# A change to a kernel

A Trainium2 kernel in raw Bass. Each change is traced through the code before it is run; then its result is given, and at the end why.

## The inputs

The reference program's inputs, by name, type and shape:

~~~text
x: float32 [1, 256, 512]
ctx_2048: float32 [1, 4096, 512]
L0_xattn_wq: float32 [512, 512]
L0_xattn_bq: float32 [512]
L0_xattn_wkv: float32 [1024, 512]
L0_xattn_bkv: float32 [1024]
L0_xattn_wp: float32 [512, 512]
L0_xattn_bp: float32 [512]
L0_attn_weight_qkv: float32 [3072, 512]
L0_attn_weight_proj: float32 [512, 2048]
L0_ffn_w_gate_up: float32 [4096, 512]
L0_ffn_w_down: float32 [512, 2048]
~~~

## The kernel

This version passes the check below. Parts that the changes do not touch are left out, as marked.

~~~python
from contextlib import ExitStack
import numpy as np
import concourse.bass as bass
from concourse import mybir
F32 = mybir.dt.float32
F32R = mybir.dt.float32r
BF16 = mybir.dt.bfloat16
ALU = mybir.AluOpType
ACT = mybir.ActivationFunctionType
AX = mybir.AxisListType
P = 128
N = 256
NT = N // P
D = 512
KT = D // P
M = 4096
H = 16
DH = D // H
HPG = P // DH
SPLIT_ROWS = 3 * DH
OT_ROWS = 64 + DH + 1
MAX_ROWS = 2
MT = M // P
CHUNKS = MT // 4
# ... lines 25 to 32 left out
QMAX = 127.0
QMIN_SCALE = 1e-8
EPS = 1e-5
CTX0 = 2
NCTX = M // D
SK = CTX0 + NCTX
SV = SK + 1
SQ0 = SK + 2
# ... lines 41 to 43 left out
class Order:
    def __init__(self, eng, sem):
        self.eng, self.sem, self.base, self.n, self.start = eng, sem, 0, 0, 0
    def step(self, instruction):
        instruction.then_inc(self.sem, 1)
        self.n += 1
        self.eng.wait_ge(self.sem, self.base + self.n)
# ... lines 51 to 57 left out
def wait(eng, sem, value):
    if positive(value):
        eng.wait_ge(sem, value)
def perceiver(nc, x_in, stream, wq_in, wp_in, bias_cols, bias_rows, out):
    with ExitStack() as ctx:
        def sem(name):
            return ctx.enter_context(nc.semaphore(name))
        def sb(name, shape, dt, scope=None):
            return (scope or ctx).enter_context(nc.sbuf_tensor(name, shape, dt))
        kh_dram = nc.dram_tensor("kh_scratch", [D, M], F32, kind="Internal").ap()
        kl_dram = nc.dram_tensor("kl_scratch", [D, M], F32, kind="Internal").ap()
        qh_dram = nc.dram_tensor("qh_scratch", [D, N], F32, kind="Internal").ap()
        ql_dram = nc.dram_tensor("ql_scratch", [D, N], F32, kind="Internal").ap()
        f_ring = [sb(f"f_ring{i}", [P, KT, D], F32) for i in range(2)]
        h_ring = [sb(f"h_ring{i}", [P, KT, D], F32R) for i in range(2)]
        l_ring = [sb(f"l_ring{i}", [P, KT, D], F32R) for i in range(2)]
        x_cur = sb("x_cur", [P, NT, D], F32)
        x_hat = sb("x_hat", [P, NT, D], F32)
# ... lines 76 to 82 stand in the diff
        tok_t = sb("tok_t", [P, KT, N], BF16)
        ident = sb("ident", [P, P], F32)
        ident_b = sb("ident_b", [P, P], BF16)
# ... lines 86 to 94 left out
        m_part = sb("m_part", [P, CHUNKS, NT], F32)
# ... lines 96 to 99 left out
        s_bias = sb("s_bias", [P, 2, NT], F32)
        s_sum = sb("s_sum", [P, 2, NT], F32)
# ... lines 102 to 129 stand in the diff
            h_ring.append(sb("h_ring2", [P, KT, D], F32R, cd))
            l_ring.append(sb("l_ring2", [P, KT, D], F32R, cd))
# ... lines 132 to 151 left out
                ht_h = sb("ht_h", [P, KT, N], F32R, d)
                ht_l = sb("ht_l", [P, KT, N], F32R, d)
# ... lines 154 to 164 stand in the diff
        dve_order_b, dve_order_c, dve_order_d = sem("dve_order_b"), sem("dve_order_c"), sem("dve_order_d")
        var_ready, rstd_ready = sem("var_ready"), sem("rstd_ready")
        quant_ready, tr_done, tr_evac = sem("quant_ready"), sem("tr_done"), sem("tr_evac")
        diag_ready, row_done, row_evac = sem("diag_ready"), sem("row_done"), sem("row_evac")
        q_done, qh_ready, ql_ready = sem("q_done"), sem("qh_ready"), sem("ql_ready")
        q_stored = sem("q_stored")
# ... lines 171 to 179 stand in the diff
        s_done, exp_done, pv_done = sem("s_done"), sem("exp_done"), sem("pv_done")
        vh_ready, ot_evac, merge_done, o_done = sem("vh_ready"), sem("ot_evac"), sem("merge_done"), sem("o_done")
# ... lines 182 to 192 left out
        down_done, down_added, out_stored = sem("down_done"), sem("down_added"), sem("out_stored")
        block = ctx.enter_context(nc.Block())
# ... lines 195 to 215 stand in the diff
            return nc.tensor.matmul(out_ap, ll, rh, start=False, stop=stop)
        def layer_norm(dve, order, nth):
            for t in range(NT):
                order.step(nc.vector.bn_stats(stats[:, t, :], x_cur[:, t, :]))
            for t in range(NT):
                order.step(nc.vector.bn_aggr(mean_var[:, t, :], stats[:, t, :]))
            nc.vector.tensor_scalar_add(var_eps[:], mean_var[:, :, 1], EPS).then_inc(var_ready, 1)
            dve.wait_ge(rstd_ready, nth)
            order.step(nc.vector.tensor_scalar(x_hat[:, 0, :], x_cur[:, 0, :], mean_var[:, 0, 0:1],
                                               rstd[:, 0:1], ALU.subtract, ALU.mult))
            return nc.vector.tensor_scalar(x_hat[:, 1, :], x_cur[:, 1, :], mean_var[:, 1, 0:1],
                                           rstd[:, 1:2], ALU.subtract, ALU.mult)
# ... lines 228 to 236 left out
        def quantize_tokens(order, values):
            quantize(order, values[:], amax[:], tok_s[:], tok_inv[:], NT)
            nc.vector.tensor_scalar_max(tok_q[:], values[:], -QMAX).then_inc(quant_ready, 1)
        def transpose_tokens():
            to = bank(4).bitcast(BF16).rearrange("p (k n) -> p k n", k=KT)
# ... lines 242 to 248 left out
        def is_last_unit(u):
            return isinstance(u, int) and u == FF_UNITS - 1
        def needs_third(u):
# ... lines 252 to 262 stand in the diff
            def store_q():
                for g in range(KT):
                    sp.wait_ge(qh_ready, g + 1)
# ... lines 266 to 320 stand in the diff
                    load(sp, 2 * i + SK + 4 + k, k)
            sp.wait_ge(o_done, NT * H)
            load(sp, FF0, 2)
            for s in (FF0 + 1, FF0 + 2):
                sp.wait_ge(l_ready, s - 2)
                load(sp, s, slot(s))
            with sp.Fori(1, FF_UNITS) as u:
                for k, which in enumerate((2, 0, 1)):
                    sp.wait_ge(l_ready, 3 * u + FF0 + k - 2)
                    load(sp, 3 * u + FF0 + k, which)
            for t in range(NT):
                sp.wait_ge(down_added, t + 1)
                sp.dma_start(out[t * P:(t + 1) * P, :], x_cur[:, t, :]).then_inc(out_stored, 16)
            sp.wait_ge(out_stored, 16 * NT)
        @block.gpsimd
        def _(pool):
# ... lines 337 to 340 left out
            nc.gpsimd.memset(ones[:], 1.0).then_inc(consts_ready, 1)
# ... lines 342 to 344 left out
            for first in (0, 64):
                order.step(nc.gpsimd.affine_select(out=pick[:], in_=pick[:], compare_op=ALU.not_equal, fill=1.0,
# ... lines 347 to 363 stand in the diff
            pool.wait_ge(o_done, NT * H)
            order.step(nc.gpsimd.memset(mask[:], 0.0))
# ... lines 366 to 370 left out
            def copy_group(g):
                wait(pool, av_done, 4 * g)
                nc.gpsimd.tensor_copy(vg_h[:], vs_h[:, :, bass.ts(g, HD)].bitcast(F32)).then_inc(vg_ready, 1)
                nc.gpsimd.tensor_copy(vg_l[:], vs_l[:, :, bass.ts(g, HD)].bitcast(F32)).then_inc(vg_ready, 1)
            def low_part(s, w):
                pool.wait_ge(h_ready, s + 1)
                nc.gpsimd.tensor_tensor(l_ring[w][:], f_ring[w][:], h_ring[w][:].bitcast(F32),
                                        ALU.subtract).then_inc(l_ready, 1)
# ... lines 379 to 384 left out
            low_part(FF0 + 1, 0)
            pool.wait_ge(var_ready, 3)
# ... lines 387 to 401 stand in the diff
                    per = KT // len(banks)
                    nc.scalar.copy(to[:, per * i:per * (i + 1), :].rearrange("p k n -> p (k n)"),
# ... lines 404 to 437 stand in the diff
            def exponentials(h, first=False):
                for c in range(CHUNKS):
                    if c == 1 and not first:
                        evacuate_output(h - 1)
                    act.wait_ge(s_done, 8 * h + c + 1)
                    wait(act, pv_done, 8 * h + c - 3)
# ... lines 444 to 451 stand in the diff
                for u in range(2):
                    act.wait_ge(xt_done, 2 * nth + u + 1)
                    nc.scalar.copy(xt_h[:, 2 * u:2 * u + 2, :].rearrange("p k n -> p (k n)"),
# ... lines 455 to 458 left out
            for u in range(2):
                act.wait_ge(lin_done, 1 + u)
                nc.scalar.copy(flat(kt_h[:, 2 * u:2 * u + 2, :]), bank(4 + u)).then_inc(linh_ready, 1)
# ... lines 462 to 475 left out
            def group(g):
                more = not is_last(g)
                def transposed_high(j):
                    act.wait_ge(pt_done, 4 * g + j + 1)
                    wait(act, av_done, 4 * g + j - 1)
                    nc.scalar.copy(flat(pt_h[:, j % 2]), bank(2)).then_inc(pth_ready, 1)
                def output_high(j):
                    act.wait_ge(av_done, 4 * g + j + 1)
# ... lines 484 to 490 stand in the diff
                        ins.then_inc(h_ready, 1)
                def next_query(u):
                    act.wait_ge(lin_done, 2 * g + 7 + u)
                    act.wait_ge(sc_done, 4 * g + 2 * u + 2)
                    nc.scalar.copy(flat(qt_h[:, 2 * u:2 * u + 2, :]), bank(4 + u)).then_inc(linh_ready, 1)
# ... lines 496 to 498 left out
                wait(act, pp_done, NT * g)
# ... lines 500 to 559 left out
            unit(FF_UNITS - 1)
# ... lines 561 to 582 stand in the diff
                for o in range(KT):
                    nc.vector.tensor_scalar(diag[:, o, :], ident[:], wp_s[:, o:o + 1], None,
                                            ALU.mult).then_inc(diag_ready, 1)
                dve.wait_ge(row_done, 1)
                for t in range(NT):
                    nc.vector.tensor_scalar(diag[:, t, :], ident[:], tok_s[:, t:t + 1], None,
                                            ALU.mult).then_inc(diag_ready, 1)
            def split_queries():
                dve.wait_ge(row_evac, 2)
                for g in range(KT):
# ... lines 593 to 634 stand in the diff
                                                   op=ALU.max, negate=True))
                order.step(nc.vector.tensor_copy(neg_hl[:, :, 0].bitcast(F32R), neg_m[:]))
                nc.vector.tensor_tensor(neg_hl[:, :, 1], neg_m[:], neg_hl[:, :, 0],
                                        ALU.subtract).then_inc(negm_ready, 1)
                dve.wait_ge(mrow_done, h + 1)
                nc.vector.tensor_copy(q_stack[p][SPLIT_ROWS:SPLIT_ROWS + MAX_ROWS, :],
                                      bank(7)[SPLIT_ROWS:SPLIT_ROWS + MAX_ROWS, 0:N]).then_inc(mrow_ready, 1)
            def normalize_output(h):
                dve.wait_ge(merge_done, h + 1)
                order.step(nc.vector.reciprocal(r_den[:], bank(7).rearrange("p (t c) -> p t c", c=64)[:, 0:NT, DH]))
# ... lines 645 to 655 stand in the diff
                chunk_maxima(h + 1, 0, 7)
# ... lines 657 to 659 left out
            with dve.Fori(0, H // 2 - 1) as i:
                order.enter(4, i, 6)
# ... lines 662 to 667 stand in the diff
            for t in range(NT):
                order.step(nc.vector.tensor_tensor(o_all[:, t, :], o_all[:, t, :], bv_row[:], ALU.add))
# ... lines 670 to 675 left out
            layer_norm(dve, order, 2).then_inc(xhat_ready, 1)
            def flat(ap):
                return ap.rearrange("p a n -> p (a n)")
            def low_of(to, whole, high_part, done):
                nc.vector.tensor_tensor(to, whole, high_part.bitcast(F32), ALU.subtract).then_inc(done, 1)
# ... lines 681 to 754 left out
            before = order.n
# ... lines 756 to 794 left out
            for t in range(NT):
                dve.wait_ge(down_done, NT * (FF_UNITS - 1) + t + 1)
                nc.vector.tensor_tensor(x_cur[:, t, :], x_cur[:, t, :], bank(4 + t), ALU.add).then_inc(down_added, 1)
        @block.tensor
        def _(pe):
            def at128(t):
                return slice(t * P, (t + 1) * P)
# ... lines 802 to 824 stand in the diff
                pe.wait_ge(diag_ready, KT + NT)
                nc.tensor.matmul(bank(6)[:, 0:N], ones[:], diag[:, 0:NT, :].rearrange("p a n -> p (a n)"),
                                 start=True, stop=True).then_inc(row_done, 1)
                pe.wait_ge(tr_evac, 5)
                for g in range(KT):
                    to = bank(7 if g < 2 else 4)[:, (g % 2) * N:(g % 2 + 1) * N]
                    for kt in range(KT):
                        last = nc.tensor.matmul(to, wq_t[:, kt, at128(g)], tok_t[:, kt, :], start=kt == 0,
# ... lines 833 to 873 stand in the diff
                for t in range(NT):
                    last = nc.tensor.matmul(bank(7)[SPLIT_ROWS:SPLIT_ROWS + MAX_ROWS, at128(t)], neg_hl[:, t, :],
# ... lines 876 to 883 left out
            def scores(h, p, loads, c):
                if c == 0:
                    pe.wait_ge(mrow_ready, h + 1)
                    pe.wait_ge(qs_loaded[p], 48 * loads)
                wait(pe, exp_done, 8 * h + c - 1)
                for k in range(4):
                    last = nc.tensor.matmul(ps[:, 2 * (c % 2) + k // 2, (k % 2) * N:(k % 2 + 1) * N],
                                            k_stack[p][0:SPLIT_ROWS + MAX_ROWS, at128(4 * c + k)],
                                            q_stack[p][0:SPLIT_ROWS + MAX_ROWS, :], start=True, stop=True)
                last.then_inc(s_done, 1)
            def values(h, p, c, half):
                if half == 0:
                    pe.wait_ge(exp_done, 8 * h + c + 1)
                    if c == 0:
                        pe.wait_ge(vh_ready, h + 1)
                        wait(pe, ot_evac, h)
# ... lines 900 to 905 left out
            MAX_TILES = (2, 3, 3, 3, 3, 2, 0, 0)
            def head(h, p, loads, next_loads, first=False):
# ... lines 908 to 913 left out
                for c in range(CHUNKS):
                    scores(h, p, loads, c)
                    before = sum(MAX_TILES[:c])
# ... lines 917 to 921 left out
                    for half in range(2):
                        if c > 0:
                            values(h, p, c - 1, half)
# ... lines 925 to 933 stand in the diff
                head(2 * i + 1, 1, i + 1, i + 2)
# ... lines 935 to 938 left out
            pe.wait_ge(o_done, NT * (H - 1))
            merge(H - 1)
            pe.wait_ge(quant_ready, 2)
            transpose_tokens().then_inc(tr_done, 1)
# ... lines 943 to 987 left out
            def group(g):
                first, more = isinstance(g, int) and g == 0, not is_last(g)
# ... lines 990 to 1136 left out
~~~

## The check

Each version is built for the chip and then run in the instruction-level simulator with its race detector on. The run must end, and the outputs must be finite and agree with the reference within bounds. A version can fail by a data race, a semaphore race, a deadlock, NaN or inf, wrong values, a read of memory that it has not written, or a refusal by the build. The simulator fills memory that was never written with NaN and refuses most reads of bytes that still belong to an earlier tile.

## Change 1, to the kernel above

~~~diff
--- before.py
+++ after.py
@@ -76,7 +76,6 @@
         o_all = sb("o_all", [P, NT, D], F32)
         biases = sb("biases", [P, 2 * KT], F32)
         bv_row = sb("bv_row", [P, D], F32)
-        bp_row = sb("bp_row", [P, D], F32)
         swp_row = sb("swp_row", [P, D], F32)
         wp_t = sb("wp_t", [P, KT, D], BF16)
         tok_q = sb("tok_q", [P, NT, D], BF16)
@@ -102,28 +101,34 @@
         s_inv = sb("s_inv", [P, 2, NT], F32)
         with ExitStack() as ab:
             v_all = sb("v_all", [P, H, MT, DH], F32, ab)
+            with ExitStack() as prep:
+                w_raw = sb("w_raw", [P, 2, D], F32, prep)
+                w_q = [sb(f"w_q{i}", [P, KT, D], BF16, prep) for i in range(2)]
+                wq_t = sb("wq_t", [P, KT, D], BF16, prep)
+                ones = sb("ones", [P, P], F32, prep)
+                diag = sb("diag", [P, KT, P], F32, prep)
+                sx_row = sb("sx_row", [P, N], F32, prep)
+                w_amax = sb("w_amax", [P, KT], F32, prep)
+                w_inv = sb("w_inv", [P, KT], F32, prep)
+                wq_s = sb("wq_s", [P, KT], F32, prep)
+                wp_s = sb("wp_s", [P, KT], F32, prep)
+            k_stack = [sb("k_stack0", [P, M], F32R, ab)]
+            q_max = [sb("q_max0", [P, N], F32R, ab)]
+            q_stack = [sb("q_stack0", [P, N], F32R, ab)]
+            v_head = [sb("v_head0", [P, MT, DH + 1], F32, ab)]
             with ExitStack() as a:
-                wkv_h = [sb(f"wkv_h{i}", [P, KT, D], F32R, a) for i in range(2)]
-                wkv_l = [sb(f"wkv_l{i}", [P, KT, D], F32R, a) for i in range(2)]
+                wkv_h, wkv_l = [], []
+                for i in range(2):
+                    wkv_h.append(sb(f"wkv_h{i}", [P, KT, D], F32R, a))
+                    wkv_l.append(sb(f"wkv_l{i}", [P, KT, D], F32R, a))
                 kh_buf = sb("kh_buf", [P, KT, D], F32R, a)
                 kl_buf = sb("kl_buf", [P, KT, D], F32R, a)
-                w_raw = sb("w_raw", [P, 2, D], F32, a)
-                w_q = sb("w_q", [P, KT, D], BF16, a)
-                wq_t = sb("wq_t", [P, KT, D], BF16, a)
-                ones = sb("ones", [P, P], F32, a)
-                diag = sb("diag", [P, KT, P], F32, a)
-                sx_row = sb("sx_row", [P, N], F32, a)
-                q_f = sb("q_f", [P, N], F32, a)
-                w_amax = sb("w_amax", [P, KT], F32, a)
-                w_inv = sb("w_inv", [P, KT], F32, a)
-                wq_s = sb("wq_s", [P, KT], F32, a)
-                wp_s = sb("wp_s", [P, KT], F32, a)
             with ExitStack() as b:
-                k_stack = [sb(f"k_stack{i}", [P, M], F32R, b) for i in range(2)]
+                k_stack.append(sb("k_stack1", [P, M], F32R, b))
                 p_ring = sb("p_ring", [P, 4, CW], F32, b)
-                v_head = [sb(f"v_head{i}", [P, MT, DH + 1], F32, b) for i in range(2)]
-                q_max = [sb(f"q_max{i}", [P, N], F32R, b) for i in range(2)]
-                q_stack = [sb(f"q_stack{i}", [P, N], F32R, b) for i in range(2)]
+                v_head.append(sb("v_head1", [P, MT, DH + 1], F32, b))
+                q_max.append(sb("q_max1", [P, N], F32R, b))
+                q_stack.append(sb("q_stack1", [P, N], F32R, b))
                 o_t = sb("o_t", [P, N], F32, b)
         with ExitStack() as cd:
             f_ring.append(sb("f_ring2", [P, KT, D], F32, cd))
@@ -154,11 +159,18 @@
         ps = ctx.enter_context(nc.psum_tensor("ps", [P, 8, 512], F32))
         def bank(i):
             return ps[:, i, :]
+        wkv_raw = v_all[:].rearrange("p h m d -> p (h m d)")[:, 0:2 * KT * D].rearrange(
+            "p (w k n) -> p w k n", w=2, k=KT)
+        bp_row = swp_row
+        q_f = diag[:, 0:NT, :].rearrange("p t n -> p (t n)")
         qh_buf = x_hat[:].rearrange("p t (g n) -> p (t g) n", n=N)
         ql_buf = o_all[:].rearrange("p t (g n) -> p (t g) n", n=N)
         f_loaded = [sem(f"f_loaded{i}") for i in range(3)]
         h_ready, l_ready = sem("h_ready"), sem("l_ready")
+        piece_loaded = [sem(f"piece_loaded{kt}") for kt in range(KT)]
+        piece_h, piece_l, wv_loaded = sem("piece_h"), sem("piece_l"), sem("wv_loaded")
         x_loaded, rows_loaded, w_loaded = sem("x_loaded"), sem("rows_loaded"), [sem("w_loaded0"), sem("w_loaded1")]
+        biases_loaded = sem("biases_loaded")
         w_used = sem("w_used")
         consts_ready = sem("consts_ready")
         pool_order, dve_order = sem("pool_order"), sem("dve_order")
@@ -171,9 +183,10 @@
         v_done, v_evac = sem("v_done"), sem("v_evac")
         k_done, kh_evac, kl_evac = sem("k_done"), sem("kh_evac"), sem("kl_evac")
         k_stored = [sem(f"k_stored{g}") for g in range(KT)]
-        ks_loaded = [[sem(f"ks_loaded{i}_{q}") for q in range(4)] for i in range(2)]
+        ks_loaded = [[sem(f"ks_loaded{i}_{half}") for half in range(2)] for i in range(2)]
         qm_loaded = [sem(f"qm_loaded{i}") for i in range(2)]
         qs_loaded = [sem(f"qs_loaded{i}") for i in range(2)]
+        k0_loaded = sem("k0_loaded")
         ones_set, gap_zeroed = sem("ones_set"), sem("gap_zeroed")
         max_done, max_read = sem("max_done"), sem("max_read")
         negm_ready, mrow_done, mrow_ready = sem("negm_ready"), sem("mrow_done"), sem("mrow_ready")
@@ -195,21 +208,24 @@
         def slot(s):
             return s % 2 if s < FF0 else (s - FF0 + 2) % 3
         def uses(s):
-            return sum(slot(r) == slot(s) for r in range(s + 1))
+            return sum(slot(r) == slot(s) for r in range(CTX0 + 1, s + 1))
         def load(sp, s, which):
             sp.dma_start(f_ring[which][:], stream[s]).then_inc(f_loaded[which], 16)
-        def parts(s, which):
-            if isinstance(s, int) and s < CTX0:
-                return wkv_h[s], wkv_l[s]
-            return h_ring[which], l_ring[which]
         def high(act, s, which, loads):
             act.wait_ge(f_loaded[which], 16 * loads)
-            nc.scalar.copy(parts(s, which)[0][:], f_ring[which][:]).then_inc(h_ready, 1)
+            nc.scalar.copy(h_ring[which][:], f_ring[which][:]).then_inc(h_ready, 1)
         def low(dve, s, which):
-            h, l = parts(s, which)
             dve.wait_ge(h_ready, s + 1)
-            nc.vector.tensor_tensor(l[:], f_ring[which][:], h[:].bitcast(F32),
+            nc.vector.tensor_tensor(l_ring[which][:], f_ring[which][:], h_ring[which][:].bitcast(F32),
                                     ALU.subtract).then_inc(l_ready, 1)
+        def first_pieces(kt):
+            return ((wkv_raw[:, 0, kt, :], wkv_h[0][:, kt, :], wkv_l[0][:, kt, :]),
+                    (f_ring[0][:, kt, :], h_ring[0][:, kt, :], l_ring[0][:, kt, :]))
+        def wait_piece(eng, kt, piece, chunk, n):
+            if kt < KT - 1:
+                eng.wait_ge(piece, 2 * kt + n)
+            else:
+                eng.wait_ge(chunk, n)
         def three_pass(out_ap, lh, ll, rh, rl, start, stop):
             nc.tensor.matmul(out_ap, lh, rh, start=start, stop=False)
             nc.tensor.matmul(out_ap, lh, rl, start=False, stop=False)
@@ -252,11 +268,14 @@
             return not isinstance(u, int) or u + 2 < FF_UNITS
         @block.sync
         def _(sp):
-            for s in range(5):
-                if s >= 2:
-                    sp.wait_ge(l_ready, s - 1)
-                load(sp, s, slot(s))
-            for half in range(2):
+            for kt in range(KT):
+                sp.dma_start(wkv_raw[:, 0, kt, :], stream[0][:, kt, :]).then_inc(piece_loaded[kt], 16)
+                sp.dma_start(f_ring[0][:, kt, :], stream[CTX0][:, kt, :]).then_inc(piece_loaded[kt], 16)
+            sp.dma_start(wkv_raw[:, 1], stream[1]).then_inc(wv_loaded, 16)
+            load(sp, CTX0 + 1, 1)
+            sp.wait_ge(l_ready, CTX0)
+            load(sp, CTX0 + 2, 0)
+            def load_wp(half):
                 sp.wait_ge(w_used, half + 1)
                 sp.dma_start((o_all, w_raw)[half][:], wp_in.rearrange("(o p) i -> p o i", p=P)[
                     :, 2 * half:2 * half + 2, :]).then_inc(w_loaded[half], 16)
@@ -266,55 +285,71 @@
                     sp.dma_start(qh_dram[g * P:(g + 1) * P, :], qh_buf[:, g, :]).then_inc(q_stored, 16)
                     sp.wait_ge(ql_ready, g + 1)
                     sp.dma_start(ql_dram[g * P:(g + 1) * P, :], ql_buf[:, g, :]).then_inc(q_stored, 16)
+            def load_q(to, done, h):
+                for r, src in enumerate((qh_dram, qh_dram, ql_dram)):
+                    sp.dma_start(to[r * DH:(r + 1) * DH, :].bitcast(F32), src[bass.ts(h, DH), :]).then_inc(done, 16)
+            def load_k(p, h, half):
+                at = slice(half * M // 2, (half + 1) * M // 2)
+                for r, src in enumerate((kh_dram, kl_dram, kh_dram)):
+                    sp.dma_start(k_stack[p][r * DH:(r + 1) * DH, at].bitcast(F32),
+                                 src[bass.ts(h, DH), at]).then_inc(ks_loaded[p][half], 16)
+            def load_k0(quarter):
+                sp.wait_ge(k_stored[0], 64 * quarter + 64)
+                for r, src in enumerate((kh_dram, kl_dram, kh_dram)):
+                    sp.dma_start(k_stack[0][r * DH:(r + 1) * DH, bass.ts(quarter, M // 4)].bitcast(F32),
+                                 src[0:DH, bass.ts(quarter, M // 4)]).then_inc(k0_loaded, 16)
             def context_chunk(i, k):
                 c = 2 * i + k
-                sp.wait_ge(l_ready, c + 4)
-                load(sp, c + 5, 1 - k)
-                if isinstance(i, int) and c == 1:
-                    store_q()
+                last = isinstance(i, int) and c == NCTX - 1
+                if k == 0 and not (isinstance(i, int) and i == 0):
+                    load_k0(i - 1)
                 for g in range(KT):
+                    if k == 1 and g == 0 and not (isinstance(i, int) and i == 0):
+                        sp.wait_ge(k0_loaded, 48 * i)
                     sp.wait_ge(kh_evac, 4 * c + g + 1)
                     sp.dma_start(kh_dram[g * P:(g + 1) * P, bass.ts(c, D)],
                                  kh_buf[:, g, :].bitcast(F32)).then_inc(k_stored[g], 16)
                     sp.wait_ge(kl_evac, 4 * c + g + 1)
                     sp.dma_start(kl_dram[g * P:(g + 1) * P, bass.ts(c, D)],
                                  kl_buf[:, g, :].bitcast(F32)).then_inc(k_stored[g], 16)
+                    if isinstance(i, int) and c == 1 and g < 2:
+                        load_wp(g)
+                    if last and g == 0:
+                        load_k0(NCTX // 2 - 1)
+                    if g == 1:
+                        sp.wait_ge(l_ready, c + 4)
+                        load(sp, c + 5, 1 - k)
             context_chunk(0, 0)
             context_chunk(0, 1)
-            with sp.Fori(1, NCTX // 2) as i:
+            store_q()
+            sp.wait_ge(q_stored, 32 * KT)
+            load_q(q_max[0], qm_loaded[0], 0)
+            load_q(q_stack[0], qs_loaded[0], 0)
+            with sp.Fori(1, NCTX // 2 - 1) as i:
                 context_chunk(i, 0)
                 context_chunk(i, 1)
+            context_chunk(NCTX // 2 - 1, 0)
+            context_chunk(NCTX // 2 - 1, 1)
+            for half in range(2):
+                load_k(1, 1, half)
             for g in range(KT):
                 sp.wait_ge(k_stored[g], 32 * NCTX)
-            sp.wait_ge(q_stored, 32 * KT)
-            def load_q(to, done, h):
-                for r, src in enumerate((qh_dram, qh_dram, ql_dram)):
-                    sp.dma_start(to[r * DH:(r + 1) * DH, :].bitcast(F32), src[bass.ts(h, DH), :]).then_inc(done, 16)
-            def load_k(p, h, quarter):
-                at = slice(quarter * M // 4, (quarter + 1) * M // 4)
-                for r, src in enumerate((kh_dram, kl_dram, kh_dram)):
-                    sp.dma_start(k_stack[p][r * DH:(r + 1) * DH, at].bitcast(F32),
-                                 src[bass.ts(h, DH), at]).then_inc(ks_loaded[p][quarter], 16)
-            for h in range(2):
-                load_q(q_max[h], qm_loaded[h], h)
-                for quarter in range(4):
-                    load_k(h, h, quarter)
-                load_q(q_stack[h], qs_loaded[h], h)
-            sp.wait_ge(l_ready, SV + 1)
-            load(sp, SV + 2, 1)
+            load_q(q_max[1], qm_loaded[1], 1)
+            load_q(q_stack[1], qs_loaded[1], 1)
             def load_head_after(h, p):
                 sp.wait_ge(max_done, 16 * h + 16)
                 load_q(q_max[p], qm_loaded[p], h + 2)
-                for quarter in range(4):
-                    sp.wait_ge(s_done, 8 * h + 2 * quarter + 2)
-                    load_k(p, h + 2, quarter)
-                sp.wait_ge(s_done, 8 * h + 8)
+                for half in range(2):
+                    sp.wait_ge(s_done, 8 * h + 4 * half + 4)
+                    load_k(p, h + 2, half)
                 load_q(q_stack[p], qs_loaded[p], h + 2)
             load_head_after(0, 0)
             with sp.Fori(0, H // 2 - 2) as i:
                 load_head_after(2 * i + 1, 1)
                 load_head_after(2 * i + 2, 0)
             load_head_after(H - 3, 1)
+            sp.wait_ge(l_ready, SV + 1)
+            load(sp, SV + 2, 1)
             with sp.Fori(0, (FF0 - SK) // 2 - 2) as i:
                 for k in range(2):
                     sp.wait_ge(l_ready, 2 * i + SK + 3 + k)
@@ -347,17 +382,27 @@
                                                    base=-first, pattern=[[-1, DH + 1]], channel_multiplier=1))
             pool.wait_ge(var_ready, 1)
             nc.gpsimd.tensor_tensor(rstd[:], var_eps[:], minus_half[:], ALU.pow).then_inc(rstd_ready, 1)
-            pool.wait_ge(ks_loaded[0][0], 48)
-            for i in range(2):
-                nc.gpsimd.memset(v_head[i][:, :, DH:DH + 1], 1.0).then_inc(ones_set, 1)
-                pool.wait_ge(ones_set, 2 * i + 1)
-                nc.gpsimd.memset(k_stack[i][SPLIT_ROWS:P, :].bitcast(F32), 1.0).then_inc(ones_set, 1)
-                pool.wait_ge(ones_set, 2 * i + 2)
+            pool.wait_ge(ql_ready, KT)
+            nc.gpsimd.memset(k_stack[0][SPLIT_ROWS:P, :].bitcast(F32), 1.0).then_inc(ones_set, 1)
+            pool.wait_ge(ones_set, 1)
+            nc.gpsimd.memset(v_head[0][:, :, DH:DH + 1], 1.0).then_inc(ones_set, 1)
+            pool.wait_ge(k_done, KT * NCTX)
+            pool.wait_ge(ones_set, 2)
+            nc.gpsimd.memset(k_stack[1][SPLIT_ROWS:P, :].bitcast(F32), 1.0).then_inc(ones_set, 1)
             def copy_v(h, p):
                 wait(pool, pv_done, 8 * h - 8)
                 nc.gpsimd.tensor_copy(v_head[p][:, :, 0:DH], v_all[:, h, :, :]).then_inc(vh_ready, 1)
-            for h in range(2):
-                copy_v(h, h)
+            pool.wait_ge(ones_set, 3)
+            pool.wait_ge(v_evac, MT - 4)
+            nc.gpsimd.tensor_copy(v_head[0][:, 0:MT - 4, 0:DH], v_all[:, 0, 0:MT - 4, :])
+            pool.wait_ge(v_evac, MT)
+            nc.gpsimd.tensor_copy(v_head[0][:, MT - 4:MT, 0:DH], v_all[:, 0, MT - 4:MT, :]).then_inc(vh_ready, 1)
+            for g in range(KT):
+                pool.wait_ge(k_stored[g], 32 * NCTX)
+            pool.wait_ge(vh_ready, 1)
+            nc.gpsimd.memset(v_head[1][:, :, DH:DH + 1], 1.0).then_inc(ones_set, 1)
+            pool.wait_ge(ones_set, 4)
+            copy_v(1, 1)
             with pool.Fori(1, H // 2) as i:
                 copy_v(2 * i, 0)
                 copy_v(2 * i + 1, 1)
@@ -387,15 +432,19 @@
             nc.gpsimd.tensor_tensor(rstd[:], var_eps[:], minus_half[:], ALU.pow).then_inc(rstd_ready, 1)
         @block.scalar
         def _(act):
-            act.dma_start(x_cur[:], x_in.rearrange("(t p) d -> p t d", p=P)).then_inc(x_loaded, 16)
+            for kt in range(KT):
+                act.wait_ge(piece_loaded[kt], 32)
+                for raw, h, _ in first_pieces(kt):
+                    nc.scalar.copy(h, raw).then_inc(piece_h if kt < KT - 1 else h_ready, 1)
+                if kt == 0:
+                    act.dma_start(biases[:], bias_cols).then_inc(biases_loaded, 16)
+                    act.dma_start(x_cur[:], x_in.rearrange("(t p) d -> p t d", p=P)).then_inc(x_loaded, 16)
             for half in range(2):
                 act.dma_start((o_all, w_raw)[half][:], wq_in.rearrange("(o p) i -> p o i", p=P)[
                     :, 2 * half:2 * half + 2, :]).then_inc(w_loaded[half], 16)
-            act.dma_start(biases[:], bias_cols).then_inc(rows_loaded, 16)
             act.dma_start(bv_row[:], bias_rows[:, 0:D]).then_inc(rows_loaded, 16)
             act.dma_start(bp_row[:], bias_rows[:, D:2 * D]).then_inc(rows_loaded, 16)
-            for s in range(3):
-                high(act, s, slot(s), uses(s))
+            act.wait_ge(biases_loaded, 16)
             def evacuate_transposed(count, banks, to):
                 act.wait_ge(tr_done, count)
                 for i, b in enumerate(banks):
@@ -404,34 +453,39 @@
                                    bank(b).bitcast(BF16)).then_inc(tr_evac, 1)
             def context_chunk(i, k):
                 c = 2 * i + k
-                wait(act, k_done, 4 * c)
-                high(act, c + 3, 1 - k, i + 2 + k)
-                for mt in range(4):
-                    act.wait_ge(v_done, 4 * c + mt + 1)
-                    nc.scalar.copy(v_all[:, :, 4 * c + mt, :],
-                                   bank(2 + mt % 2).rearrange("p (h d) -> p h d", d=DH)).then_inc(v_evac, 1)
-                if isinstance(i, int) and c == 0:
-                    evacuate_transposed(1, (4,), tok_t)
-                    evacuate_transposed(2, (5, 6), wq_t)
-                    act.wait_ge(rows_loaded, 48)
-                if isinstance(i, int) and c == 1:
-                    evacuate_transposed(3, (7, 4), wp_t)
-                    act.wait_ge(row_done, 1)
-                    nc.scalar.copy(swp_row[:], bank(5)).then_inc(row_evac, 1)
-                    act.wait_ge(row_done, 2)
-                    nc.scalar.copy(sx_row[:], bank(6)[:, 0:N]).then_inc(row_evac, 1)
+                first, second = (isinstance(i, int) and c == n for n in range(2))
+                if not first:
+                    act.wait_ge(v_done, 4 * c)
+                    high(act, c + 3, 1 - k, i + 1)
                 for g in range(KT):
                     act.wait_ge(k_done, 4 * c + g + 1)
                     wait(act, k_stored[g], 32 * c)
                     nc.scalar.activation(kh_buf[:, g, :], bank(g % 2), ACT.Identity,
                                          bias=biases[:, KT + g:KT + g + 1]).then_inc(kh_evac, 1)
+                    if first and g == 1:
+                        act.wait_ge(wv_loaded, 16)
+                        nc.scalar.copy(wkv_h[1][:], wkv_raw[:, 1]).then_inc(h_ready, 1)
+                if first:
+                    high(act, CTX0 + 1, 1, 1)
+                if second:
+                    evacuate_transposed(1, (4,), tok_t)
+                    evacuate_transposed(2, (5, 6), wq_t)
+                for mt in range(4):
+                    if second and mt == 3:
+                        evacuate_transposed(3, (7, 4), wp_t)
+                    act.wait_ge(v_done, 4 * c + mt + 1)
+                    nc.scalar.copy(v_all[:, :, 4 * c + mt, :],
+                                   bank(2 + mt % 2).rearrange("p (h d) -> p h d", d=DH)).then_inc(v_evac, 1)
+                if second:
+                    act.wait_ge(row_done, 1)
+                    nc.scalar.copy(swp_row[:], bank(5)).then_inc(row_evac, 1)
+                    act.wait_ge(row_done, 2)
+                    nc.scalar.copy(sx_row[:], bank(6)[:, 0:N]).then_inc(row_evac, 1)
             context_chunk(0, 0)
             context_chunk(0, 1)
             with act.Fori(1, NCTX // 2) as i:
                 context_chunk(i, 0)
                 context_chunk(i, 1)
-            act.wait_ge(k_done, KT * NCTX)
-            high(act, SV, 1, uses(SV))
             def evacuate_output(h):
                 act.wait_ge(pv_done, 8 * h + 8)
                 nc.scalar.copy(o_t[0:OT_ROWS, :], bank(6)[0:OT_ROWS, 0:N]).then_inc(ot_evac, 1)
@@ -444,8 +498,10 @@
                     nc.scalar.activation(p_ring[:, c % 4, :], ps[:, 2 * (c % 2):2 * (c % 2) + 2, :].rearrange(
                         "p b n -> p (b n)"), ACT.Exp, scale=XSCALE).then_inc(exp_done, 1)
             exponentials(0, first=True)
-            with act.Fori(1, H) as h:
+            with act.Fori(1, H - 1) as h:
                 exponentials(h)
+            high(act, SV, 1, uses(SV))
+            exponentials(H - 1)
             evacuate_output(H - 1)
             evacuate_transposed(4, (4,), tok_t)
             def normalized_high(nth):
@@ -484,7 +540,7 @@
                     nc.scalar.copy(ot_h[:, j, :], bank(3)[:, 0:N]).then_inc(oth_ready, 1)
                 def half_high(w, half):
                     if half == 0:
-                        act.wait_ge(f_loaded[w], 16 * (g + SQ0 // 2 + 2))
+                        act.wait_ge(f_loaded[w], 16 * (g + SQ0 // 2 + w))
                     at = slice(half * KT // 2, (half + 1) * KT // 2)
                     ins = nc.scalar.copy(h_ring[w][:, at, :], f_ring[w][:, at, :])
                     if half == 1:
@@ -561,22 +617,18 @@
         @block.vector
         def _(dve):
             order = Order(dve, dve_order)
-            for s in range(3):
-                low(dve, s, slot(s))
-            dve.wait_ge(x_loaded, 16)
-            order.step(layer_norm(dve, order, 1))
-            quantize_tokens(order, x_hat)
-            dve.wait_ge(rows_loaded, 48)
-            for t in range(NT):
-                order.step(nc.vector.tensor_tensor(x_cur[:, t, :], x_cur[:, t, :], bp_row[:], ALU.add))
+            for kt in range(KT):
+                for n, (raw, h, l) in enumerate(first_pieces(kt)):
+                    wait_piece(dve, kt, piece_h, h_ready, n + 1)
+                    nc.vector.tensor_tensor(l, raw, h.bitcast(F32), ALU.subtract).then_inc(
+                        piece_l if kt < KT - 1 else l_ready, 1)
+            dve.wait_ge(biases_loaded, 16)
             def quantize_weight_half(nth, scales):
                 half = nth % 2
                 raw = (o_all, w_raw)[half]
                 dve.wait_ge(w_loaded[half], 16 * (nth // 2 + 1))
                 quantize(order, raw[:], w_amax[:, 0:2], scales[:, 2 * half:2 * half + 2], w_inv[:, 0:2], 2)
-                if nth == 2:
-                    dve.wait_ge(tr_done, 2)
-                nc.vector.tensor_scalar_max(w_q[:, 2 * half:2 * half + 2, :], raw[:], -QMAX).then_inc(w_used, 1)
+                nc.vector.tensor_scalar_max(w_q[nth // 2][:, 2 * half:2 * half + 2, :], raw[:], -QMAX).then_inc(w_used, 1)
                 dve.wait_ge(w_used, nth + 1)
             def weight_and_token_rows():
                 dve.wait_ge(consts_ready, 3)
@@ -593,42 +645,65 @@
                     dve.wait_ge(q_done, g // 2 + 1)
                     at = slice((g % 2) * N, (g % 2 + 1) * N)
                     order.step(nc.vector.scalar_tensor_tensor(
-                        out=q_f[:], in0=bank(7 if g < 2 else 4)[:, at], scalar=wq_s[:, g:g + 1], in1=sx_row[:],
+                        out=q_f, in0=bank(7 if g < 2 else 4)[:, at], scalar=wq_s[:, g:g + 1], in1=sx_row[:],
                         op0=ALU.mult, op1=ALU.mult))
-                    nc.vector.tensor_scalar(qh_buf[:, g, :].bitcast(F32R), q_f[:], biases[:, g:g + 1], None,
+                    nc.vector.tensor_scalar(qh_buf[:, g, :].bitcast(F32R), q_f, biases[:, g:g + 1], None,
                                             ALU.add).then_inc(qh_ready, 1)
                     dve.wait_ge(qh_ready, g + 1)
-                    nc.vector.scalar_tensor_tensor(out=ql_buf[:, g, :].bitcast(F32R), in0=q_f[:], scalar=biases[:, g:g + 1],
+                    nc.vector.scalar_tensor_tensor(out=ql_buf[:, g, :].bitcast(F32R), in0=q_f, scalar=biases[:, g:g + 1],
                                                    in1=qh_buf[:, g, :], op0=ALU.add,
                                                    op1=ALU.subtract).then_inc(ql_ready, 1)
                     dve.wait_ge(ql_ready, g + 1)
+            def k_low(c, g):
+                dve.wait_ge(kh_evac, 4 * c + g + 1)
+                nc.vector.scalar_tensor_tensor(out=kl_buf[:, g, :], in0=bank(g % 2),
+                                               scalar=biases[:, KT + g:KT + g + 1],
+                                               in1=kh_buf[:, g, :].bitcast(F32), op0=ALU.add,
+                                               op1=ALU.subtract).then_inc(kl_evac, 1)
+            k_low(0, 0)
+            k_low(0, 1)
+            dve.wait_ge(h_ready, CTX0 + 1)
+            nc.vector.tensor_tensor(wkv_l[1][:], wkv_raw[:, 1], wkv_h[1][:].bitcast(F32),
+                                    ALU.subtract).then_inc(l_ready, 1)
+            k_low(0, 2)
+            k_low(0, 3)
+            dve.wait_ge(x_loaded, 16)
+            order.step(layer_norm(dve, order, 1))
+            low(dve, CTX0 + 1, 1)
+            quantize_tokens(order, x_hat)
+            quantize_weight_half(0, wq_s)
+            k_low(1, 0)
+            low(dve, CTX0 + 2, 0)
+            k_low(1, 1)
+            quantize_weight_half(1, wq_s)
+            k_low(1, 2)
+            k_low(1, 3)
+            for nth in (2, 3):
+                quantize_weight_half(nth, wp_s)
+            dve.wait_ge(rows_loaded, 32)
+            for t in range(NT):
+                order.step(nc.vector.tensor_tensor(x_cur[:, t, :], x_cur[:, t, :], bp_row[:], ALU.add))
+            weight_and_token_rows()
+            split_queries()
+            def chunk_maxima(h, first, last, mc0=0):
+                for j in range(first, last):
+                    dve.wait_ge(max_done, 16 * h + 2 * mc0 + j + 1)
+                    nc.vector.reduce_max(m_part[:, mc0 + j // NT, j % NT:j % NT + 1], bank(4 + j % 2),
+                                         AX.X).then_inc(max_read, 1)
             def context_chunk(i, k):
                 c = 2 * i + k
-                low(dve, c + 3, 1 - k)
-                if isinstance(i, int) and c == 1:
-                    for nth in (2, 3):
-                        quantize_weight_half(nth, wp_s)
-                    weight_and_token_rows()
-                    split_queries()
                 for g in range(KT):
-                    dve.wait_ge(kh_evac, 4 * c + g + 1)
-                    nc.vector.scalar_tensor_tensor(out=kl_buf[:, g, :], in0=bank(g % 2),
-                                                   scalar=biases[:, KT + g:KT + g + 1],
-                                                   in1=kh_buf[:, g, :].bitcast(F32), op0=ALU.add,
-                                                   op1=ALU.subtract).then_inc(kl_evac, 1)
-            for nth in (0, 1):
-                quantize_weight_half(nth, wq_s)
-            context_chunk(0, 0)
-            context_chunk(0, 1)
+                    k_low(c, g)
+                    if g == 1:
+                        low(dve, c + 3, 1 - k)
+                if k == 0:
+                    chunk_maxima(0, 0, 4, 2 * i - 2)
             with dve.Fori(1, NCTX // 2) as i:
                 context_chunk(i, 0)
                 context_chunk(i, 1)
+            chunk_maxima(0, 12, 16)
             order = Order(dve, dve_order_b)
-            def chunk_maxima(h, first, last):
-                for j in range(first, last):
-                    dve.wait_ge(max_done, 16 * h + j + 1)
-                    nc.vector.reduce_max(m_part[:, j // NT, j % NT:j % NT + 1], bank(4 + j % 2),
-                                         AX.X).then_inc(max_read, 1)
+            nc.vector.memset(bank(6)[0:OT_ROWS, 0:N], 0.0).then_inc(gap_zeroed, 1)
             def minus_maximum(h, p):
                 dve.wait_ge(max_read, 16 * h + 16)
                 order.step(nc.vector.tensor_reduce(neg_m[:], m_part[:].rearrange("p c t -> p t c"), axis=AX.X,
@@ -645,11 +720,7 @@
                 for t in range(NT):
                     nc.vector.tensor_scalar(o_all[:, t, bass.ts(h, DH)], bank(7)[:, 64 * t:64 * t + DH],
                                             r_den[:, t:t + 1], None, ALU.mult).then_inc(o_done, 1)
-            nc.vector.memset(bank(6)[0:OT_ROWS, 0:N], 0.0).then_inc(gap_zeroed, 1)
-            chunk_maxima(0, 0, 16)
             minus_maximum(0, 0)
-            low(dve, SV, 1)
-            dve.wait_ge(ones_set, 4)
             chunk_maxima(1, 0, 16)
             minus_maximum(1, 1)
             def head(h, p):
@@ -662,6 +733,7 @@
                 head(2 * i + 1, 1)
                 head(2 * i + 2, 0)
                 order.leave(4, H // 2 - 1)
+            low(dve, SV, 1)
             for h in (H - 2, H - 1):
                 normalize_output(h)
             dve.wait_ge(o_done, NT * H)
@@ -802,23 +874,24 @@
             def split_chunk(s):
                 pe.wait_ge(h_ready, s + 1)
                 pe.wait_ge(l_ready, s + 1)
-            def transpose_weights(banks):
+            def transpose_weights(which, banks):
                 for kt in range(KT):
                     to = bank(banks[kt // 2]).bitcast(BF16)
                     for ot in range(KT):
                         last = nc.tensor.transpose(to[:, (kt % 2) * D + ot * P:(kt % 2) * D + (ot + 1) * P],
-                                                   w_q[:, ot, at128(kt)], ident_b[:])
+                                                   w_q[which][:, ot, at128(kt)], ident_b[:])
                 return last
             def prepare_queries():
                 pe.wait_ge(consts_ready, 3)
                 pe.wait_ge(quant_ready, 1)
                 transpose_tokens().then_inc(tr_done, 1)
                 pe.wait_ge(w_used, 2)
-                transpose_weights((5, 6)).then_inc(tr_done, 1)
-            def project_queries():
+                transpose_weights(0, (5, 6)).then_inc(tr_done, 1)
+            def transpose_wp():
                 pe.wait_ge(w_used, 4)
                 pe.wait_ge(tr_evac, 3)
-                transpose_weights((7, 4)).then_inc(tr_done, 1)
+                transpose_weights(1, (7, 4)).then_inc(tr_done, 1)
+            def project_queries():
                 pe.wait_ge(diag_ready, KT)
                 nc.tensor.matmul(bank(5), ones[:], diag[:].rearrange("p a n -> p (a n)"), start=True,
                                  stop=True).then_inc(row_done, 1)
@@ -833,41 +906,65 @@
                                                 stop=kt == KT - 1)
                     if g % 2 == 1:
                         last.then_inc(q_done, 1)
+            def maximum_tile(j, to, k_at, p, before):
+                wait(pe, max_read, before - 1)
+                nc.tensor.matmul(bank(to), q_max[p][0:SPLIT_ROWS, at128(j % NT)], k_stack[p][0:SPLIT_ROWS, k_at],
+                                 start=True, stop=True).then_inc(max_done, 1)
             def context_chunk(i, k):
                 c = 2 * i + k
-                split_chunk(c + CTX0)
+                first, second, last_one = (isinstance(i, int) and c == n for n in (0, 1, NCTX - 1))
+                if not first:
+                    split_chunk(c + CTX0)
+                for g in range(KT):
+                    wait(pe, kl_evac, 4 * c + g - 1)
+                    for kt in range(KT):
+                        if first and g == 0:
+                            wait_piece(pe, kt, piece_h, h_ready, 2)
+                            wait_piece(pe, kt, piece_l, l_ready, 2)
+                        last = three_pass(bank(g % 2), wkv_h[0][:, kt, at128(g)], wkv_l[0][:, kt, at128(g)],
+                                          h_ring[k][:, kt, :], l_ring[k][:, kt, :], kt == 0, kt == KT - 1)
+                    last.then_inc(k_done, 1)
+                if first:
+                    split_chunk(CTX0)
+                if second:
+                    prepare_queries()
                 for mt in range(4):
+                    if second and mt == 3:
+                        transpose_wp()
                     wait(pe, v_evac, 4 * c + mt - 1)
                     for kt in range(KT):
                         last = three_pass(bank(2 + mt % 2), h_ring[k][:, kt, at128(mt)], l_ring[k][:, kt, at128(mt)],
                                           wkv_h[1][:, kt, :], wkv_l[1][:, kt, :], kt == 0, kt == KT - 1)
                     last.then_inc(v_done, 1)
-                if isinstance(i, int) and c == 0:
-                    prepare_queries()
-                if isinstance(i, int) and c == 1:
+                    if k == 0 and not first:
+                        if mt == 0:
+                            pe.wait_ge(qm_loaded[0], 48)
+                            pe.wait_ge(k0_loaded, 48 * i)
+                            pe.wait_ge(ql_ready, KT)
+                        maximum_tile(mt, 4 + mt % 2, bass.ts(2 * i - 2 + mt // NT, D), 0,
+                                     0 if mt < 2 else 4 * i - 4 + mt)
+                    if last_one and mt in (1, 2):
+                        pe.wait_ge(k0_loaded, 48 * 4)
+                        for j in (10 + 2 * mt, 11 + 2 * mt):
+                            maximum_tile(j, 4 + j % 2, slice(j // NT * D, (j // NT + 1) * D), 0, j)
+                if k == 1 and not second:
+                    pe.wait_ge(max_read, 4 * i)
+                if second:
                     project_queries()
-                for g in range(KT):
-                    wait(pe, kl_evac, 4 * c + g - 1)
-                    for kt in range(KT):
-                        last = three_pass(bank(g % 2), wkv_h[0][:, kt, at128(g)], wkv_l[0][:, kt, at128(g)],
-                                          h_ring[k][:, kt, :], l_ring[k][:, kt, :], kt == 0, kt == KT - 1)
-                    last.then_inc(k_done, 1)
             context_chunk(0, 0)
             context_chunk(0, 1)
-            with nc.tensor.Fori(1, NCTX // 2) as i:
+            with nc.tensor.Fori(1, NCTX // 2 - 1) as i:
                 context_chunk(i, 0)
                 context_chunk(i, 1)
+            context_chunk(NCTX // 2 - 1, 0)
+            context_chunk(NCTX // 2 - 1, 1)
             def maximum_pass(h, p, loads, first, last):
                 for j in range(first, last):
-                    mc, t = j // NT, j % NT
                     if j == 0:
                         pe.wait_ge(qm_loaded[p], 48 * loads)
-                    if j % 4 == 0:
-                        pe.wait_ge(ks_loaded[p][j // 4], 48 * loads)
-                    wait(pe, max_read, 16 * h + j - 1)
-                    nc.tensor.matmul(bank(4 + j % 2), q_max[p][0:SPLIT_ROWS, at128(t)],
-                                     k_stack[p][0:SPLIT_ROWS, mc * D:(mc + 1) * D], start=True,
-                                     stop=True).then_inc(max_done, 1)
+                    if j % 8 == 0:
+                        pe.wait_ge(ks_loaded[p][j // 8], 48 * (loads - 1 + p))
+                    maximum_tile(j, 4 + j % 2, slice(j // NT * D, (j // NT + 1) * D), p, 16 * h + j)
             def maximum_rows(h):
                 pe.wait_ge(negm_ready, h + 1)
                 wait(pe, o_done, NT * h - NT)
@@ -925,9 +1022,8 @@
                         elif not first:
                             values(h - 1, 1 - p, CHUNKS - 1, half)
                         maxima(before + min(2 + half, MAX_TILES[c]))
-            maximum_pass(0, 0, 1, 0, 16)
             maximum_rows(0)
-            pe.wait_ge(ones_set, 4)
+            pe.wait_ge(ones_set, 3)
             pe.wait_ge(gap_zeroed, 1)
             head(0, 0, 1, 1, first=True)
             with nc.tensor.Fori(0, H // 2 - 1) as i:
~~~

### Trace

1. The diff in order.
   - Buffers: `bp_row` becomes an alias of `swp_row`, and `q_f` an alias of `diag`. `wkv_raw` is a view of `v_all`. A `prep` scope now lies under `k_stack0`, `q_max0`, `q_stack0` and `v_head0`; scopes `a` and `b` follow.
   - Semaphores: new `piece_loaded`, `piece_h`, `piece_l`, `wv_loaded`, `biases_loaded` and `k0_loaded`. `ks_loaded` goes from quarters to halves.
   - Helpers: `uses` counts from stream 3. `parts` goes; `first_pieces` and `wait_piece` arrive.
   - Sync: piecewise first loads, `load_k0`, earlier query loads, and a later `load(SV + 2)`.
   - Pool: new waits for the memsets, and the head-0 V copy in two parts.
   - Scalar: K evacuation now precedes V evacuation; `high(SV)` moves.
   - Vector: `k_low`, weight quantization spread out, head-0 maxima inside the context loop, `low(SV)` moved.
   - Tensor: K before V in each chunk, head-0 maximum tiles in banks 4 and 5, `ones_set` wait 3.

2. Space and overlay of `prep`. Its tensors' sizes are 4096 (`w_raw`) + 8192 (`w_q`) + 4096 (`wq_t`) + 512 + 2048 + 1024 + 64 = 20032 bytes. The four tensors above it take 16384 + 1024 + 1024 + 4224 = 22656. Does Pool's memset of `k_stack[0]` meet a live reader? It waits `ql_ready` 4. That follows `q_done`, `row_evac` 2 and the Tensor transposes, so `wq_t`, `diag`, `sx_row` and `w_q` are finished. Sync's loads follow `q_stored`. Closed.

3. Aliases. `bp_row` is read by the `x_cur` adds, each an `order.step`, before `weight_and_token_rows` increments `diag_ready`. Scalar writes `swp_row` only after `row_done` 1, which needs `diag_ready` 4. `q_f` is written after `row_evac` 2, by when both row matmuls have read `diag`. Both close.

4. First streams. The last pieces give `h_ready` 2 and `l_ready` 2, and the `wkv[1]` split gives 3 and 3. `split_chunk(CTX0)` waits for 3 of each before V. Scalar's first `v_all` write waits `v_done` 1, so both reads of `wkv_raw` precede it. `load(CTX0 + 2, 0)` waits `l_ready` 2, the last low piece of `f_ring[0]`. `piece_loaded[kt]` is waited at 32, its whole total.

5. Load counts. Chunk 1 takes stream 4 from slot 0 at 16; chunk 2 takes 5 from slot 1 at 32; chunk 7 takes 10 from slot 0 at 64 (streams 4, 6, 8, 10). `uses(SV)` counts 3, 5, 7, 9, 11, which is 5. In `half_high`, the threshold g + 6 + w drops two loads of slot 0 and one of slot 1. All agree.

6. Early progress. Does `load_wp(1)`, needing `w_used` 2, stall Sync? Vector reaches it after `k_low(1, 1)`, whose own wait is for `kh_evac` 6. `transpose_wp` needs `w_used` 4, after `k_low(1, 3)`; Tensor finishes those K groups before V. No cycle appears.

7. `load_k0`. At i = 1 it waits `k_stored[0]` 64, both stores of chunks 0 and 1; the final one waits 256. Sync waits `k0_loaded` 48*i before a further quarter can be issued, so Tensor's 48*i cannot be filled by a later load. The Trainium skill's page on DMA says only the full count shows that data has landed, and these waits are full counts.

8. Head-0 maxima. At i = 1, 2, 3 Vector waits `max_done` 1..4, 5..8, 9..12. Tensor's `wait max_read 4*i` frees banks 4 and 5 between groups. Chunk 7 issues tiles 12..15; tile 14 waits `max_read` 13, which Vector supplies after all K lows. Those K groups precede V on Tensor, so there is no deadlock. For head 2, `ks_loaded[0]` is waited at 48*(2-1+0) = 48, its first load.

9. Scope `b` over `a`. `k_stack1` covers exactly `wkv_h0` and `wkv_l0`, both free at `k_done` 32. `p_ring` covers the V weights and is written after `s_done`, behind Tensor's V matmuls. `v_head1` and the q tensors lie over `kh_buf` and wait for `k_stored` 256. `o_t` is written in `exponentials(1)`, behind the head-1 queries that follow that wait. Closed.

10. PSUM handover into head 0, banks 0 and 1. Chunk 7's last K reads are `kh_evac` 32 and `kl_evac` 32. `scores(0, ..., 0)` waits `mrow_ready` 1, and Vector signals it after those lows. Closed.

11. Banks 2 and 3. Scalar now evacuates V after K: `nc.scalar.copy(v_all[:, :, 4 * c + mt, :], bank(2 + mt % 2)...)`, then `v_evac`. In chunk 7 Tensor's own waits are `v_evac` 27, 28, 29 and 30 for mt = 0..3. Reads 31 (mt 2, bank 2) and 32 (mt 3, bank 3) are left unwaited. Which wait covers them before `scores(0, 0, 1, 1)` writes `ps[:, 2 * (c % 2) + k // 2, ...]`, banks 2 and 3?
   - `exp_done` is waited at 8*0+1-1 = 0, so `wait` emits nothing.
   - `mrow_ready` 1 and `gap_zeroed` come from Vector, whose last link to Scalar is `kh_evac` 32, now before the V copies.
   - `ones_set` 3 comes from Pool's memset behind `k_done` 32; Pool's `v_evac` 32 wait stands after it.
   - `qs_loaded[0]` came during the context phase. `qm_loaded[1]` and `ks_loaded[1]`, which head-1 maximum tiles need, come from Sync, which never waits `v_evac`.
   - `vh_ready` 1 does carry `v_evac` 32, but Tensor takes it in `values(..., 0, 0)`, called in trip c = 1 after `scores(..., 1)`. In trip c = 0, `first` skips `values`.

   Nothing printed orders the two final Scalar reads against the matmuls. Before the change the V copies preceded K evacuation, so the `kh_evac`, Vector, `mrow_ready` chain covered them. Parts of `head` are left out; no printed line there supplies this link.

12. The late `SV` work. Scalar's `high(SV)` precedes `exponentials(H - 1)` and Vector's low follows its loop, which needs nothing from the last exponentials. Sync's `load(SV + 2)` waits `l_ready` 12 and only `l_ready` frees it. No cycle.

13. Pool's first part of the head-0 copy has no increment, but the second part's does. Each core finishes its share of one instruction before the next, so `vh_ready` covers both.

14. One fault stands: banks 2 and 3 may be rewritten while Scalar still reads V tiles 30 and 31. The Trainium skill's page on PSUM demands a guard by bank and quadrant between engines. The forecast is a data race reported at head 0's second score chunk, with the left-out lines of `head` as the remaining doubt.

Verdict before the run: it fails with a data race (chance of passing: 12 in 100).

### Result

The version failed with a data race.

~~~text
PsumBankConflict: PSUM bank conflict (core 0): PE WRITE(ps) and the earlier Activation READ(ps) both use PSUM bank 2, partitions 0-31, and nothing orders them: the earlier instruction is Activation instruction #93 and engine PE is only synchronized with Activation instructions through #92.
Prior Instruction I-857 : ACT TensorCopy out=[dt.float32@v_all_set:R[Activation_tmp_862][[16384, 128], [1024, 16], [1, 32]]] in=[dt.float32@ps_set+1024:[[4096, 128], [1, 512]]]  update:S[v_evac]++1
Current Instruction I-3029 :  PE Matmult out=[dt.float32@ps_set+1024:[[4096, 128], [1, 256]]] in=[dt.float32r@q_stack0_set:[[256, 98], [1, 256]], dt.float32r@k_stack0_set+512:[[4096, 98], [1, 128]]] start_tensor_calc=True stop_tensor_calc=True tile_size=(128, 128) tile_position=(0, 0) 
  F
~~~

## Trying a fix

Step 11 found it. I-857 is the Activation copy of V tile 30 (mt 2, bank 2), instruction #93; I-3029 is PE's score matmul for chunk 1, synchronized only through #92. A `v_evac` wait of `MT` before head 0 covers banks 2 and 3.

~~~diff
--- before.py
+++ after.py
@@ -1024,4 +1024,5 @@
                         maxima(before + min(2 + half, MAX_TILES[c]))
             maximum_rows(0)
+            pe.wait_ge(v_evac, MT)
             pe.wait_ge(ones_set, 3)
             pe.wait_ge(gap_zeroed, 1)
~~~

Scalar increments `v_evac` four times in each of eight chunks, so 32 is its full total and covers both last V copies. Those copies wait only for `v_done`, already issued by Tensor, so no deadlock arises. No space changes. The remaining risk is a later fault that this conflict hid, in scope `b` or in the moved `SV` work, where left-out lines take part. Chance of passing: 82 in 100.

The patched version passed the check.

The run confirms that a wait for 32 orders the scores behind the V copies in the simulator; the patched version was not run on a chip. It cures banks 2 and 3, but also holds the c = 0 scores, which write banks 0 and 1; a wait inside `scores` before c = 1 would leave them free. "Those copies wait only for `v_done`" is false by program order: Scalar first passes `act.wait_ge(k_done, 4 * c + g + 1)` and `wait(act, k_stored[g], 32 * c)`.

## Why change 1 failed

The code lacks an order that the Trainium skill's page on PSUM requires between two engines on one bank and quadrant. A wait on K evacuation covers the V copies only while they stand before it on Scalar. That was so in the kernel before the change, and the chain through Vector to `mrow_ready` then protected banks 2 and 3. A chip is exposed too: by that page, an overlap raises `PSUM_COLLISION` and spoils reads. Whether the timing overlaps there is not run.

The trace in hindsight. The forecast before the first run was right. Step 11 decided it, by listing waits that Tensor holds before the c = 1 scores and following them back to Scalar. The message settles its doubt for bank 2. It does not name bank 3, but the wait for 32 in the patched version covers that bank as well.

The recounts of 20032 and 22656 bytes, `uses(SV)` 5, the `k_stored[0]` waits 64 and 256, and the `v_evac` waits 27 to 30 agree with the code.

Steps 11 and 12 rest partly on left-out lines. For step 11 the message shows that none of them supplied the order for bank 2. For step 12 the patched version's pass shows no deadlock.

To carry over. When a change reorders two kinds of evacuation on one engine, list the last reads of each PSUM bank that the matmul loop leaves unwaited. Then check that the next phase's first write to that bank still waits, through some chain, on that bank's last read, or on an instruction that the same engine completes after it.
